# A change to a kernel

A Trainium2 kernel in Tile for eight cores. Each change is traced through the code before it is run; then its result is given, and at the end why.

## The inputs

From the reference program:

~~~python
kernel_name = 'mk_hybrid_d1_jaxref_r8_314518'
~~~

The reference program's inputs, by name, type and shape, before any split over the cores:

~~~text
L0_attn_a_x: bfloat16 [1, 2048, 128]
L0_attn_a_W_K: bfloat16 [16, 64, 128]
L0_attn_a_W_Q: bfloat16 [16, 64, 128]
L0_attn_a_W_V: bfloat16 [16, 64, 128]
L0_attn_a_W_O: bfloat16 [128, 1024]
L0_attn_b_w_qkv: bfloat16 [384, 128]
L0_attn_b_b_qkv: bfloat16 [384]
L0_attn_b_w_out: bfloat16 [128, 128]
L0_attn_b_b_out: bfloat16 [128]
L0_ffn_w_red: bfloat16 [128, 16]
L0_ffn_wg: bfloat16 [8, 16]
L0_ffn_w1: bfloat16 [8, 128, 512]
L0_ffn_b1: bfloat16 [8, 512]
L0_ffn_w2: bfloat16 [8, 512, 128]
L0_ffn_b2: bfloat16 [8, 128]
~~~

## The kernel

This version passes the check below. Parts that the changes do not touch are left out, as marked.

~~~python
from contextlib import ExitStack
import concourse.bass as bass
from concourse import mybir
from concourse.kernels.custom_comms.mesh import (
    tile_mesh_allgather_device,
    tile_mesh_alltoall_device,
)
F32 = mybir.dt.float32
BF = mybir.dt.bfloat16
U32 = mybir.dt.uint32
AF = mybir.ActivationFunctionType
ALU = mybir.AluOpType
AX = mybir.AxisListType
CORES = ("core_a", "core_b", "hbm")
GROUPS = [list(range(8))]
def input_shard_spec():
    return {
        "L0_attn_a_W_K": (CORES, None, None),
        "L0_attn_a_W_Q": (CORES, None, None),
        "L0_attn_a_W_V": (CORES, None, None),
    }
def kernel(tc, ins, outs):
    with ExitStack() as ctx:
        _build(ctx, tc, ins, outs)
H = mybir.dt.float16
I32 = mybir.dt.int32
ET = mybir.EngineType
S4_SAFE = (75.0 / 16.0) ** 4
def _build(ctx, tc, ins, outs):
# ... lines 30 to 32 left out
    sb = ctx.enter_context(tc.tile_pool(name="sb", bufs=1))
    wk = ctx.enter_context(tc.tile_pool(name="wk", bufs=3))
    psS = ctx.enter_context(tc.tile_pool(name="psS", bufs=2, space=bass.MemoryType.PSUM))
    psZ = ctx.enter_context(tc.tile_pool(name="psZ", bufs=1, space=bass.MemoryType.PSUM))
    psM = ctx.enter_context(tc.tile_pool(name="psM", bufs=1, space=bass.MemoryType.PSUM))
    psD = ctx.enter_context(tc.tile_pool(name="psD", bufs=1, space=bass.MemoryType.PSUM))
    def s_tile(nm, dt=F32):
        return psS.tile([128, 2, 512 if dt == F32 else 1024], dt, tag="s", name=nm)
    def z_tile(nm):
        return psZ.tile([128, 2, 512], F32, tag="z", name=nm)
    def m_tile(nm, dt=F32):
        return psM.tile([128, 512 if dt == F32 else 1024], dt, tag="m", name=nm)
    def d_tile(nm, dt=F32):
        return psD.tile([128, 512 if dt == F32 else 1024], dt, tag="d", name=nm)
    mm = nc.tensor.matmul
    tr = nc.tensor.transpose
    V = nc.vector
    stt = nc.vector.scalar_tensor_tensor
    nc.scalar.preload_act_table_set("natural_log_exp_and_others")
    xs = sb.tile([128, 16, 128], BF, name="xs")
    xv = x[0, :, :].rearrange("(j b p) d -> j p b d", j=4, p=128)
    wqkv_a = sb.tile([128, 3, 128], BF, name="wqkv_a")
    load = nc.sync.dma_start
    load(out=xs[:, 0:4, :], in_=xv[0])
    for i, nm in enumerate(("L0_attn_a_W_Q", "L0_attn_a_W_K", "L0_attn_a_W_V")):
# ... lines 58 to 60 left out
    wo = sb.tile([128, 8, 128], BF, name="wo")
    load(out=wo[:], in_=ins["L0_attn_a_W_O"].rearrange("m (c f) -> m c f", c=8))
    wred = sb.tile([128, 16], BF, name="wred")
    load(out=wred[:], in_=ins["L0_ffn_w_red"][:, :])
    wg = sb.tile([8, 16], BF, name="wg")
    load(out=wg[:], in_=ins["L0_ffn_wg"][:, :])
    w1r = sb.tile([128, 8, 512], BF, name="w1r")
    w1b = sb.tile([128, 8, 512], BF, name="w1b")
    w2 = sb.tile([128, 8, 4, 128], BF, name="w2")
# ... lines 70 to 76 left out
    xo = sb.tile([128, 2, 128], BF, name="xo")
# ... lines 78 to 82 left out
    b2r = sb.tile([128, 1024], BF, name="b2r")
    wl = sb.tile([128, 3, 128], BF, name="wl")
    load(out=wl[:], in_=ins["L0_attn_b_w_qkv"].rearrange("(c o) d -> o c d", c=3))
    bl = sb.tile([128, 3], BF, name="bl")
    load(out=bl[:], in_=ins["L0_attn_b_b_qkv"].rearrange("(c o) -> o c", c=3))
    wob = sb.tile([128, 128], BF, name="wob")
    load(out=wob[:], in_=ins["L0_attn_b_w_out"][:, :])
    bob = sb.tile([128, 128], BF, name="bob")
    load(out=bob[:], in_=ins["L0_attn_b_b_out"][:].partition_broadcast(128))
    wz = sb.tile([128, 512], BF, name="wz")
    V.memset(wz[:], 0.0)
    idf = sb.tile([128, 128], F32, name="idf")
# ... lines 95 to 97 left out
    idb = sb.tile([128, 128], BF, name="idb")
    idh = sb.tile([128, 128], H, name="idh")
    epsc = sb.tile([128, 1], F32, name="epsc")
    V.memset(epsc[:], 1e-5)
    mhalf = sb.tile([128, 8], F32, name="mhalf")
    V.memset(mhalf[:], -0.5)
    neg1 = sb.tile([128, 1], F32, name="neg1")
    V.memset(neg1[:], -1.0)
    e8 = sb.tile([128, 8], F32, name="e8")
    V.memset(e8[:], 2.718281828459045)
    V.memset(b2r[:], 0.0)
    zsm = sb.tile([128, 32], BF, name="zsm")
    V.memset(zsm[:], 0.0)
    load(out=w1b[0:1, :, :], in_=zsm[:])
    onesf = sb.tile([128, 128], F32, name="onesf")
    V.memset(onesf[:], 1.0)
    caus = sb.tile([128, 2, 128], BF, name="caus")
# ... lines 115 to 117 left out
    VV = sb.tile([128, 16, 2, 65], H, name="VV")
    nc.gpsimd.memset(VV[:, :, :, 64:65], 1.0)
    wT = sb.tile([128, 3, 128], BF, name="wT")
    xT = sb.tile([128, 2048], H, name="xT")
    QT = sb.tile([128, 2048], H, name="QT")
    KT = sb.tile([128, 2048], H, name="KT")
    def prep_stats(js):
        n = 4 * len(js)
        nm = "".join(map(str, js))
        st = wk.tile([128, n, 6], F32, tag=f"st{n}", name=f"st{nm}_{len(recv)}")
        s = wk.tile([128, 4, n], F32, tag=f"lns{n}", name=f"lns{nm}_{len(recv)}")
        r = wk.tile([128, 2, n], F32, tag=f"lnr{n}", name=f"lnr{nm}_{len(recv)}")
        d, v = s[:, 0, :], s[:, 1, :]
        def bn(k):
            V.bn_stats(out=st[:, k, :], in_=xs[:, 4 * js[0] + k, :])
        def small(fast):
            V.tensor_sub(d, st[:, :, 1], st[:, :, 4])
            V.tensor_add(v, st[:, :, 2], st[:, :, 5])
            V.tensor_add(s[:, 3, :], st[:, :, 1], st[:, :, 4])
            stt(out=d, in0=d, scalar=32.0, in1=d, op0=ALU.mult, op1=ALU.mult)
            V.tensor_add(v, v, d)
            if fast:
                nc.scalar.activation(s[:, 2, :], v, AF.Ln, scale=1.0 / 128, bias=epsc[:])
                nc.scalar.activation(r[:, 0, :], s[:, 2, :], AF.Exp, scale=-0.5)
            else:
                V.tensor_scalar(out=s[:, 2, :], in0=v, scalar1=1.0 / 128, scalar2=1e-5, op0=ALU.mult, op1=ALU.add)
                nc.gpsimd.tensor_tensor(out=r[:, 0, :], in0=s[:, 2, :], in1=mhalf[:, 0:n], op=ALU.pow)
        def nmr():
            stt(out=r[:, 1, :], in0=s[:, 3, :], scalar=-0.5, in1=r[:, 0, :], op0=ALU.mult, op1=ALU.mult)
        return r, bn, small, nmr
    def prep_apply(j, r, k0, engs):
        xn = wk.tile([128, 4, 128], H, tag="xn", name=f"xn{j}_{len(recv)}")
        for b in range(4):
            if engs[b] is nc.scalar:
                nc.scalar.activation(xn[:, b, :], xs[:, 4 * j + b, :], AF.Identity, scale=r[:, 0, k0 + b : k0 + b + 1],
                                     bias=r[:, 1, k0 + b : k0 + b + 1])
            else:
                engs[b].tensor_scalar(out=xn[:, b, :], in0=xs[:, 4 * j + b, :], scalar1=r[:, 0, k0 + b : k0 + b + 1],
                                      scalar2=r[:, 1, k0 + b : k0 + b + 1], op0=ALU.mult, op1=ALU.add)
        return xn
    def prep_xT(j, xn, mk):
        pt = mk(f"pt{j}_{len(recv)}", H)
        for b in range(4):
            tr(pt[:, 128 * b : 128 * b + 128], xn[:, b, :], idh[:])
        yield
        V.tensor_copy(xT[:, 512 * j : 512 * j + 512], pt[:, 0:512])
    def prep_qk(j, i, dst, mk, copies):
        cs = slice(512 * j, 512 * j + 512)
        pq = mk(f"pqk{j}_{i}_{len(recv)}")
        mm(pq[:], wT[:, i, :], xT[:, cs], start=True, stop=True)
        yield
        for eng, lo, hi in copies:
            (eng.copy if eng is nc.scalar else eng.tensor_copy)(dst[:, 512 * j + lo : 512 * j + hi], pq[:, lo:hi])
    def prep_v(j, mk):
        pv = mk(f"pv{j}_{len(recv)}")
        for b in range(4):
            mm(pv[:, 128 * b : 128 * b + 128], xT[:, 512 * j + 128 * b : 512 * j + 128 * b + 128], wT[:, 2, :],
               start=True, stop=True, skip_group_check=True)
        yield
        V.tensor_copy(VV[:, 4 * j : 4 * j + 4, :, 0:64], pv[:].rearrange("p (b h e) -> p b h e", b=4, h=2))
    def run(gen):
        try:
            while True:
                next(gen)
        except StopIteration as e:
            return e.value
    def s1_tile(nm, dt=F32):
        return s_tile(nm, dt)[:, 0, :]
    def prep(j, mk):
        r, bn, small, nmr = prep_stats((j,))
        for k in range(4):
            bn(k)
        small(True)
        nmr()
        run(prep_xT(j, prep_apply(j, r, 0, [V] * 4), mk))
        run(prep_qk(j, 0, QT, mk, [(V, 0, 512)]))
        run(prep_qk(j, 1, KT, mk, [(V, 0, 512)]))
        run(prep_v(j, mk))
    recv = []
    send = [sb.tile([128, 512], H, name=f"send{j}") for j in range(4)]
    def slow_attention(send2):
# ... lines 199 to 202 left out
        cneg = sb.tile([128, 128], F32, name="cneg")
        V.tensor_scalar(out=cneg[:], in0=pcm[:, 0:128], scalar1=-1.0, scalar2=1e30, op0=ALU.add, op1=ALU.mult)
        for j in range(4):
            zn = wk.tile([128, 4, 2, 64], H, tag="zn", bufs=2, name=f"szn{j}")
            for q4 in range(4):
                qb = 4 * j + q4
                for h in range(2):
                    hr_ = slice(64 * h, 64 * h + 64)
                    S = wk.tile([128, 2048], F32, tag="sS", bufs=1, name=f"sS{qb}_{h}")
# ... lines 212 to 219 left out
                    mxs = wk.tile([128, 3], F32, tag="mxs", name=f"smx{qb}_{h}")
                    V.tensor_reduce(out=mxs[:, 0:1], in_=S[:, 0:n], axis=AX.X, op=ALU.max)
                    V.tensor_scalar(out=mxs[:, 1:2], in0=mxs[:, 0:1], scalar1=-0.125, scalar2=None, op0=ALU.mult)
                    P = wk.tile([128, 2048], BF, tag="sP", bufs=1, name=f"sP{qb}_{h}")
# ... lines 224 to 226 left out
                    for kb in range(qb + 1):
                        pp = m_tile(f"spp{qb}_{h}_{kb}", BF)
                        tr(pp[:, 0:128], P[:, 128 * kb : 128 * kb + 128], idb[:])
                        PT = wk.tile([128, 128], BF, tag="sPT", bufs=2, name=f"sPT{qb}_{h}_{kb}")
# ... lines 231 to 239 left out
    def exchange(j, src, stream):
        rv = sb.tile([128, 8, 64], H, name="recv" + stream)
        tile_mesh_alltoall_device(tc, rv[:], src[:].rearrange("p (s t) -> p s t", s=8),
                                  replica_groups=GROUPS, stream=stream)
        recv.append(rv)
    ZW = 80
    off = (0, ZW - 65)
    vflat = VV[:].rearrange("p k h e -> p k (h e)")
    units = [(j, kb) for j in range(4) for kb in range(4 * j + 4)]
    Ss, Ps, zs, norms = {}, {}, {}, []
    def score(i):
        j, kb = units[i]
        c0 = max(0, kb - 4 * j)
        w = 512 - 128 * c0
        S = Ss[i] = s_tile(f"S{i}")
        for h in range(2):
            mm(S[:, h, 0:w], KT[64 * h : 64 * h + 64, 128 * kb : 128 * kb + 128],
               QT[64 * h : 64 * h + 64, 512 * j + 128 * c0 : 512 * j + 512], start=True, stop=True)
    def soft(i):
        j, kb = units[i]
        c0 = max(0, kb - 4 * j)
        w = 512 - 128 * c0
        P = Ps[i] = wk.tile([128, 2, 512], BF, tag="P", bufs=5, name=f"P{i}")
        nc.scalar.activation(P[:, :, 0:w], Ss.pop(i)[:, :, 0:w], AF.Exp, scale=0.125)
        if kb >= 4 * j:
            V.tensor_mul(P[:, :, 0:128], P[:, :, 0:128], caus[:])
    def values(i):
        j, kb = units[i]
        c0 = max(0, kb - 4 * j)
        if kb == 0:
            zs[j] = z_tile(f"z{j}")
        z, P = zs[j], Ps.pop(i)
        for h in range(2):
            for qb in range(c0, 4):
                mm(z[:, h, ZW * qb : ZW * qb + ZW], P[:, h, 128 * (qb - c0) : 128 * (qb - c0) + 128],
                   vflat[:, kb, (130 - ZW) * h : (130 - ZW) * h + ZW], start=(kb == 0 and qb == 0), stop=(kb == 4 * j + qb), skip_group_check=True)
        if kb == 4 * j + 3:
            norms.append(normalise(j))
    def normalise(j):
        zv = zs[j][:, :, 0 : 4 * ZW].rearrange("p h (q e) -> p h q e", q=4)
        rl = wk.tile([128, 2, 4], F32, tag="rl", name=f"rl{j}")
        for h in range(2):
            V.reciprocal(rl[:, h, :], zv[:, h, :, off[h] + 64])
        zn = wk.tile([128, 4, 2, 64], H, tag="zn", bufs=2, name=f"zn{j}")
# ... lines 284 to 288 left out
        for qb in range(4):
            tr(pz[:, 128 * qb : 128 * qb + 128], zn[:, qb].rearrange("p h e -> p (h e)"), idh[:])
        yield
        V.tensor_copy(send[j][:], pz[:, 0:512])
        exchange(j, send[j], f"a{j}")
    def step(gens, n=1):
        for _ in range(n):
            while gens:
                try:
                    next(gens[0])
                    break
                except StopIteration:
                    gens.pop(0)
    badi = sb.tile([128, 1], I32, name="badi")
    def flag_g():
        Mh = sb.tile([128, 2, 128], BF, name="Mh")
        for h in range(2):
            pm = m_tile(f"pm{h}")
            mm(pm[:, 0:128], wqkv_a[64 * h : 64 * h + 64, 0, :], wqkv_a[64 * h : 64 * h + 64, 1, :], start=True,
               stop=True)
            yield
            V.tensor_copy(Mh[:, h, :], pm[:, 0:128])
            yield
        pm2 = m_tile("pm2")
        for h in range(2):
            mm(pm2[:, 128 * h : 128 * h + 128], Mh[:, h, :], Mh[:, h, :], start=True, stop=True,
               skip_group_check=True)
        yield
        sqc = sb.tile([128, 256], F32, name="sqc")
        sqj = sb.tile([128, 2, 128], F32, name="sqj")
        sq4 = sb.tile([128, 2], F32, name="sq4")
        V.tensor_copy(sqc[:], pm2[:, 0:256])
        V.tensor_mul(sqj[:].rearrange("p a b -> p (a b)"), sqc[:], sqc[:])
        V.tensor_reduce(out=sq4[:], in_=sqj[:], axis=AX.X, op=ALU.add)
        yield
        pm3 = m_tile("pm3")
        mm(pm3[:, 0:2], onesf[:], sq4[:], start=True, stop=True)
        yield
        badf = sb.tile([128, 2], F32, name="badf")
        badm = sb.tile([128, 1], F32, name="badm")
        V.tensor_scalar(out=badf[:], in0=pm3[:, 0:2], scalar1=S4_SAFE, scalar2=0.0, op0=ALU.is_lt, op1=ALU.is_equal)
        V.tensor_reduce(out=badm[:], in_=badf[:], axis=AX.X, op=ALU.max)
        badg = sb.tile([128, 8, 1], F32, name="badg")
        tile_mesh_allgather_device(tc, badg[:], badm[:], "R p f -> S p R f", replica_groups=GROUPS, stream="bad")
        yield
        flags.append(badg)
    flags = []
    c64 = sb.tile([128, 64], H, name="c64")
    nc.gpsimd.memset(c64[:], 1.0)
# ... lines 338 to 341 left out
    hm = sb.tile([128, 16], F32, name="hm")
# ... lines 343 to 347 left out
    hr = sb.tile([128, 4], F32, name="hr")
    V.tensor_reduce(out=hr[:], in_=hm[:].rearrange("p (g i) -> p i g", i=4), axis=AX.X, op=ALU.add)
    row0 = sb.tile([128, 128], BF, name="row0")
    nc.gpsimd.memset(row0[:], 0.0)
    nc.gpsimd.memset(row0[0:1, :], 1.0)
    iota8 = sb.tile([128, 8], F32, name="iota8")
    nc.gpsimd.iota(iota8[:], pattern=[[1, 8]], base=0, channel_multiplier=0, allow_small_or_imprecise_dtypes=True)
    W1 = sb.tile([128, 8, 512], H, name="W1")
    def w1_g():
        for e in range(8):
            nc.gpsimd.tensor_tensor(out=W1[:, e, :], in0=w1r[:, e, :], in1=w1b[:, e, :], op=ALU.subtract)
            yield
    load(out=b2r[0:1, :], in_=ins["L0_ffn_b2"].rearrange("e d -> (e d)").unsqueeze(0))
    xnt = {}
    for nm in ("m1b0", "lb0", "m2b0", "m1b1", "lb1", "m2b1"):
        xnt[nm] = sb.tile([128, 128], F32, name="xn_" + nm)
        nc.gpsimd.memset(xnt[nm][:, 0:1], 1.0)
    va2 = []
    for b in range(2):
        va = sb.tile([128, 2, 16, 9], H, name=f"va{b}")
# ... lines 368 to 371 left out
    before = sb.tile([128, 8, 8], F32, name="before")
# ... lines 373 to 375 left out
    Wm = sb.tile([128, 2, 9, 2], F32, name="Wm")
# ... lines 377 to 382 left out
    sta = [sb.tile([128, 9, 18], F32, name=f"sta{b}") for b in range(2)]
    for b in range(2):
        nc.gpsimd.memset(sta[b][:, 8, :], 0.0)
    woT = sb.tile([128, 8, 128], BF, name="woT")
    G = sb.tile([128, 8], F32, name="G")
    wlT = sb.tile([128, 4, 128], H, name="wlT")
    def out_w():
        for hf in range(2):
            po = m_tile(f"po{hf}", BF)
            for c in range(4):
                tr(po[:, 128 * c : 128 * c + 128], wo[:, 4 * hf + c, :], idb[:])
            yield
            V.tensor_copy(woT[:, 4 * hf : 4 * hf + 4, :].rearrange("p a b -> p (a b)"), po[:, 0:512])
            yield
    def gate_w():
        pg = m_tile("pg", BF)
        tr(pg[0:16, 0:128], wred[:], idb[:])
        yield
        wredT = sb.tile([16, 128], F32, name="wredT")
        V.tensor_copy(wredT[:], pg[0:16, 0:128])
        wredC = sb.tile([16, 128], F32, name="wredC")
        V.tensor_scalar(out=wredC[:], in0=wredT[:], scalar1=wredT[:, 0:1], scalar2=None, op0=ALU.subtract)
        wgf = sb.tile([8, 16], F32, name="wgf")
        sq = sb.tile([8, 16], F32, name="sq")
        nw = sb.tile([8, 2], F32, name="nw")
        V.tensor_copy(wgf[:], wg[:])
        V.tensor_mul(sq[:], wgf[:], wgf[:])
        V.tensor_reduce(out=nw[:, 0:1], in_=sq[:], axis=AX.X, op=ALU.add)
        V.tensor_scalar_max(nw[:, 0:1], nw[:, 0:1], 1e-8)
        nc.gpsimd.tensor_tensor(out=nw[:, 1:2], in0=nw[:, 0:1], in1=mhalf[0:8, 0:1], op=ALU.pow)
        yield
        yield
        V.tensor_scalar(out=wgf[:], in0=wgf[:], scalar1=nw[:, 1:2], scalar2=None, op0=ALU.mult)
        yield
        pg2 = m_tile("pg2")
        tr(pg2[0:16, 0:8], wgf[:], idf[0:8, 0:8])
        yield
        wgT = sb.tile([16, 8], F32, name="wgT")
        V.tensor_copy(wgT[:], pg2[0:16, 0:8])
        yield
        pg3 = m_tile("pg3")
        mm(pg3[:, 0:8], wredC[:], wgT[:], start=True, stop=True)
        yield
        V.tensor_copy(G[:], pg3[:, 0:8])
        yield
    def lin_w():
        wl2 = sb.tile([128, 3, 128], H, name="wl2")
        wlc = sb.tile([128, 3], F32, name="wlc")
        V.tensor_copy(wlc[:], wl[:, :, 0])
        for c in range(3):
            V.tensor_scalar(out=wl2[:, c, :], in0=wl[:, c, :], scalar1=wlc[:, c : c + 1], scalar2=None,
                            op0=ALU.subtract)
        V.tensor_scalar_add(wl2[:, 0:2, 0], bl[:, 0:2], 1.0)
        V.tensor_copy(wl2[:, 2:3, 0], bl[:, 2:3])
        wobh = sb.tile([128, 128], H, name="wobh")
        V.tensor_copy(wobh[:], wob[:])
        yield
        pl = m_tile("pl", H)
        for c in range(3):
            tr(pl[:, 128 * c : 128 * c + 128], wl2[:, c, :], idh[:])
        tr(pl[:, 384:512], wobh[:], idh[:])
        yield
        V.tensor_copy(wlT[:].rearrange("p a b -> p (a b)"), pl[:, 0:512])
        yield
    pfx = ""
    def out_proj(b, mk):
        pa = mk(pfx + f"pa{b}")
        for j in (2 * b, 2 * b + 1):
            p0 = 64 * (j % 2)
            for c in range(8):
                mm(pa[p0 : p0 + 64, 0:128], recv[j][:, c, :], woT[:, c, :], start=(c == 0), stop=(c == 7),
                   skip_group_check=True)
            yield
        x1 = sb.tile([128, 128], F32, name=pfx + f"x1_{b}")
        V.tensor_add(x1[:], pa[:, 0:128], xo[:, b, :])
        return x1[:]
    def norm(src, nm, mk):
        xn = xnt[nm[-4:] if nm[-4:] in xnt else nm[-3:]]
        st = wk.tile([128, 6], F32, tag="st1", name=pfx + nm + "st")
        ag = wk.tile([128, 4], F32, tag="ag1", name=pfx + nm + "ag")
        V.bn_stats(out=st[:], in_=src)
        V.bn_aggr(out=ag[:, 0:2], in_=st[:])
        V.tensor_scalar_add(ag[:, 2:3], ag[:, 1:2], 1e-5)
        nc.gpsimd.tensor_tensor(out=ag[:, 3:4], in0=ag[:, 2:3], in1=mhalf[:, 0:1], op=ALU.pow)
        yield
        V.tensor_scalar(out=xn[:, 1:128], in0=src[:, 1:128], scalar1=ag[:, 0:1], scalar2=ag[:, 3:4],
                        op0=ALU.subtract, op1=ALU.mult)
        yield
        t = mk(nm + "xT")
        tr(t[:, 0:128], xn[:], idf[:])
        yield
        xb = wk.tile([128, 128], H, tag="xb" + nm[-2:], name=pfx + nm + "xb")
        V.tensor_copy(xb[:], t[:, 0:128])
        return t, xb
    def gate(t, nm, copy):
        xf = wk.tile([128, 128], F32, tag="xf", name=pfx + nm + "xf")
        copy(xf[:], t[:, 0:128])
        yield
        lg = t[:, 128:136]
        mm(lg, xf[:], G[:], start=True, stop=True, skip_group_check=True)
        mx = wk.tile([128, 8], F32, tag="mx", name=pfx + nm + "mx")
        ix = wk.tile([128, 8], U32, tag="ix", name=pfx + nm + "ix")
        u = wk.tile([128, 8], F32, tag="u", name=pfx + nm + "u")
        eu = wk.tile([128, 8], F32, tag="eu", name=pfx + nm + "eu")
        sm = wk.tile([128, 3], F32, tag="sm", name=pfx + nm + "sm")
        g = wk.tile([128, 8], F32, tag="g", name=pfx + nm + "g")
        oh = wk.tile([128, 8], H, tag="oh", name=pfx + nm + "oh")
        yield
        V.max(out=mx[:], in_=lg)
        V.tensor_scalar(out=u[:], in0=lg, scalar1=mx[:, 0:1], scalar2=None, op0=ALU.subtract)
        nc.gpsimd.tensor_tensor(out=eu[:], in0=e8[:], in1=u[:], op=ALU.pow)
        V.max_index(out=ix[:], in_max=mx[:], in_values=lg)
        V.tensor_copy(sm[:, 0:1], ix[:, 0:1])
        V.tensor_scalar(out=oh[:], in0=iota8[:], scalar1=sm[:, 0:1], scalar2=None, op0=ALU.is_equal)
        yield "oh", oh
        V.tensor_reduce(out=sm[:, 1:2], in_=eu[:], axis=AX.X, op=ALU.add)
        V.reciprocal(sm[:, 2:3], sm[:, 1:2])
        V.tensor_scalar(out=g[:], in0=oh[:], scalar1=sm[:, 2:3], scalar2=None, op0=ALU.mult)
        return oh, g
    def accumulate(acc, y, g, e, nm, dst):
        if dst is None:
            na = wk.tile([128, 128], F32, tag="acc" + nm[-2:], name=f"{nm}acc{e}")
            dst = na[:]
        stt(out=dst, in0=y, scalar=g[:, e : e + 1], in1=acc, op0=ALU.mult, op1=ALU.add)
        return dst
    def moe_masked(src, nm, mk, dst):
        t, xb = (yield from norm(src, nm, mk))
        oh, g = yield from gate(t, nm, V.tensor_copy)
        xm = sb.tile([128, 8, 128], H, name=pfx + nm + "xm")
        for hf in range(2):
            bc = mk(f"{nm}bc{hf}")
            for i in range(4):
                e = 4 * hf + i
                mm(bc[:, 128 * i : 128 * i + 128], oh[:, e : e + 1].to_broadcast([128, 128]), idh[:],
                   start=True, stop=True, skip_group_check=True)
            yield
            V.tensor_mul(xm[:, 4 * hf : 4 * hf + 4, :], bc[:].rearrange("p (e t) -> p e t", e=4),
                         xb[:].unsqueeze(1).to_broadcast([128, 4, 128]))
            yield
        hp = mk(nm + "h")
        for f in range(4):
            if f:
                yield
            for e in range(8):
                mm(hp[:, 128 * f : 128 * f + 128], W1[:, e, 128 * f : 128 * f + 128], xm[:, e, :],
                   start=(f == 0 and e == 0), stop=(e == 7), skip_group_check=True)
        hs = wk.tile([128, 512], H, tag="hm", bufs=1, name=pfx + nm + "hs")
        yield
        nc.scalar.activation(hs[:], hp[:], AF.Gelu)
        yield
        acc = src
        for eg in range(2):
            y = mk(f"{nm}y{eg}")
            mm(y[:], row0[:], b2r[:, 512 * eg : 512 * eg + 512], start=True, stop=False, skip_group_check=True)
            for f in range(4):
                mm(y[:].rearrange("p (e d) -> p e d", e=4), hs[:, 128 * f : 128 * f + 128],
                   w2[:, 4 * eg : 4 * eg + 4, f, :], start=False, stop=(f == 3), skip_group_check=True)
                if f % 2:
                    yield
            for i in range(4):
                e = 4 * eg + i
                acc = accumulate(acc, y[:, 128 * i : 128 * i + 128], g, e, nm, dst if e == 7 else None)
                if i % 2:
                    yield
        return acc
    def moe_dense(src, nm, mk, dst):
        t, xb = yield from norm(src, nm, mk)
        zt = z_tile(nm + "y")
        for eg in range(2):
            mm(zt[:, eg, :], row0[:], b2r[:, 512 * eg : 512 * eg + 512], start=True, stop=False,
               skip_group_check=True)
        hps = []
        for pr in range(4):
            hp = s_tile(f"{nm}h{pr}")
            for i in range(2):
                for f in range(4):
                    mm(hp[:, i, 128 * f : 128 * f + 128], W1[:, 2 * pr + i, 128 * f : 128 * f + 128], xb[:],
                       start=True, stop=True, skip_group_check=True)
            hps.append(hp)
            if pr == 0:
                oh, g = yield from gate(t, nm, nc.scalar.copy)
        acc = src
        for pr in range(4):
            hs = wk.tile([128, 2, 512], H, tag="hd", name=f"{nm}hs{pr}")
            nc.scalar.activation(hs[:], hps[pr][:], AF.Gelu)
            for i in range(2):
                e = 2 * pr + i
                y = zt[:, e // 4, 128 * (e % 4) : 128 * (e % 4) + 128]
                for f in range(4):
                    mm(y, hs[:, i, 128 * f : 128 * f + 128], w2[:, e, f, :], start=False, stop=(f == 3),
                       skip_group_check=True)
                acc = accumulate(acc, y, g, e, nm, dst if e == 7 else None)
        return acc
    def lin_attn(b, x2, mk, mk2, scores):
        nm = f"{pfx}lb{b}"
        t0, xb = yield from norm(x2, nm, mk)
        x2b = sb.tile([128, 128], F32, name=pfx + f"x2b{b}")
        nc.gpsimd.tensor_tensor(out=x2b[:], in0=x2, in1=bob[:], op=ALU.add)
# ... lines 581 to 585 left out
        E = sb.tile([128, 384], F32, name=pfx + nm + "E")
        kt = sb.tile([128, 128], H, name=pfx + nm + "kt")
        qkT = sb.tile([128, 2, 128], H, name=pfx + nm + "qkT")
# ... lines 589 to 595 left out
        stt(out=kt[:], in0=E[:, 256:384], scalar=1.0, in1=t[:, 256:384], op0=ALU.min, op1=ALU.max)
        stt(out=qkT[:].rearrange("p a b -> p (a b)"), in0=E[:, 0:256], scalar=1.0, in1=t[:, 0:256],
            op0=ALU.min, op1=ALU.max)
        yield
        pst = mk(nm + "pst")
        mm(pst[:, 0:288], kt[:], va[:].rearrange("p g h e -> p (g h e)"), start=True, stop=True)
        stm = sb.tile([128, 2, 16, 9], F32, name=pfx + nm + "stm")
        st = sb.tile([128, 2, 9], F32, name=pfx + nm + "st_")
        V.tensor_mul(stm[:], pst[:, 0:288].rearrange("p (g h e) -> p g h e", g=2, h=16),
                     hm[:].unsqueeze(1).unsqueeze(3).to_broadcast([128, 2, 16, 9]))
        V.tensor_reduce(out=st[:], in_=stm[:].rearrange("p g h e -> p g e h"), axis=AX.X, op=ALU.add)
        tile_mesh_allgather_device(tc, sta[b][:, 0:8, :], st[:].rearrange("p g e -> p (g e)"), "R p f -> S p R f",
                                   replica_groups=GROUPS, stream=pfx + f"st{b}")
        yield
        Qx = sb.tile([128, 4, 128], H, name=pfx + nm + "Qx")
        for i in range(4):
            V.tensor_scalar(out=Qx[:, i, :], in0=qkT[:, 0, :], scalar1=hr[:, i : i + 1], scalar2=None, op0=ALU.mult)
        A = sb.tile([128, 16, 64], BF, name=pfx + nm + "A")
        for rgs, view in scores(nm):
            yield
            for k, rg in enumerate(rgs):
                gs = slice(32 * rg, 32 * rg + 32)
                for par in range(2):
                    ts = slice(64 * par, 64 * par + 64)
                    mm(view[64 * par : 64 * par + 64, k, 0:256], qkT[gs, 1, ts], Qx[gs, :, ts],
                       start=True, stop=True, skip_group_check=True, tile_position=(32 * rg, 64 * par))
            n = len(rgs)
            V.tensor_mul(A[:, 4 * rgs[0] : 4 * rgs[0] + 4 * n, :].rearrange("p (k i) t -> p k i t", k=n),
                         view[:, :, 0:256].rearrange("p k (i t) -> p k i t", t=64),
                         c64[:].unsqueeze(1).unsqueeze(1).to_broadcast([128, n, 4, 64]))
        yield
        pc = mk(nm + "pc")
        for par in range(2):
            for h in range(16):
                mm(pc[64 * par : 64 * par + 64, 9 * h : 9 * h + 9], A[:, h, :], va[:, par, h, :],
                   start=(h == 0), stop=False, skip_group_check=True)
        yield
        sw = sb.tile([128, 2, 18, 9], F32, name=pfx + nm + "sw")
# ... lines 634 to 636 left out
        pre = sb.tile([128, 2, 9], F32, name=pfx + nm + "pre")
        V.tensor_reduce(out=pre[:], in_=sw[:].rearrange("p a c e -> p a e c"), axis=AX.X, op=ALU.add)
        Sx = sb.tile([128, 2, 16, 9], BF, name=pfx + nm + "Sx")
        V.tensor_mul(Sx[:], pre[:].unsqueeze(2).to_broadcast([128, 2, 16, 9]),
                     hm[:].unsqueeze(1).unsqueeze(3).to_broadcast([128, 2, 16, 9]))
        for par in range(2):
            mm(pc[64 * par : 64 * par + 64, 0:144], qkT[:, 0, 64 * par : 64 * par + 64],
               Sx[:, par].rearrange("p h e -> p (h e)"), start=False, stop=True, skip_group_check=True)
        yield
        den = sb.tile([128, 16], F32, name=pfx + nm + "den")
        rden = sb.tile([128, 16], F32, name=pfx + nm + "rden")
        cx = sb.tile([128, 128], H, name=pfx + nm + "cx")
# ... lines 649 to 656 left out
        cxT = sb.tile([128, 128], H, name=pfx + nm + "cxT")
        V.tensor_copy(cxT[:], pct[:, 0:128])
        yield
        pob = mk(nm + "pob")
        mm(pob[:, 0:128], cxT[:], wlT[:, 3, :], start=True, stop=True)
        x3 = sb.tile([128, 128], F32, name=pfx + nm + "x3")
        V.tensor_add(x3[:], pob[:, 0:128], x2b[:])
        return x3[:]
    def scores_d(nm):
        for rg in range(4):
            t = d_tile(f"{nm}pS{rg}")
            yield (rg,), t[:].unsqueeze(1)
    def scores_s(nm):
        for pr in range(2):
            t = s_tile(f"{nm}pS{pr}")
            yield (2 * pr, 2 * pr + 1), t
    def finish(b, x4):
        fin = sb.tile([128, 8, 128], BF, name=pfx + f"fin{b}")
        tile_mesh_allgather_device(tc, fin[:], x4, "R p f -> S p R f", replica_groups=GROUPS, stream=pfx + f"fin{b}")
        ov = out[0, 1024 * b : 1024 * b + 1024, :].rearrange("(g c t) d -> g t c d", g=2, c=8)
        for g in range(2):
            (nc.sync if g == 0 else nc.scalar).dma_start(out=ov[g], in_=fin[64 * g : 64 * g + 64])
    def carry():
        V.tensor_reduce(out=sta[1][:, 8, 0:9], in_=sta[0][:].rearrange("p c (g e) -> p e c g", g=2), axis=AX.XY,
                        op=ALU.add)
    x4 = [sb.tile([128, 128], BF, name=f"x4_{b}") for b in range(2)]
    def chain_a():
        nmr23()
        xn2 = prep_apply(2, r23, 0, [V] * 4)
        xn3 = prep_apply(3, r23, 4, [nc.gpsimd] * 4)
        yield
        for j, xn in ((2, xn2), (3, xn3)):
            for gen in (prep_xT(j, xn, d_tile), prep_qk(j, 0, QT, d_tile, [(V, 0, 512)]),
                        prep_qk(j, 1, KT, d_tile, [(V, 0, 512)]), prep_v(j, d_tile)):
                yield from gen
                yield
        x1 = yield from out_proj(0, d_tile)
        out0.append((yield from moe_masked(x1, "m1b0", d_tile, None)))
    def chain_b():
        yield from prep_qk(1, 1, KT, m_tile, [(V, 0, 512)])
        yield
        yield
        yield
        yield from prep_v(1, m_tile)
        yield
        for gen in (out_w(), gate_w(), lin_w(), flag_g()):
            yield from gen
            yield
    out0 = []
    def warm(n):
        t = z_tile(f"warm{len(warms)}")
        warms.append(n)
        for _ in range(n):
            mm(t[:, 0, :], wz[:, 0:128], wz[:], start=True, stop=True, skip_group_check=True)
    warms = []
    with tc.manual_schedule(engines={ET.PE, ET.Activation, ET.DVE, ET.Pool}):
# ... lines 713 to 716 left out
        r23, bn23, small23, nmr23 = prep_stats((2, 3))
# ... lines 718 to 749 left out
        warm(1)
        run(prep_qk(1, 0, QT, m_tile, [(nc.scalar, 0, 512)]))
        for k in range(4):
            bn23(k)
        soft(2)
        score(3)
        values(0)
        for k in range(4, 8):
            bn23(k)
        soft(3)
        score(4)
        small23(True)
        values(1)
        ca, cb, cw = [chain_a()], [chain_b()], [w1_g()]
        N = len(units)
        for i in range(4, N):
            soft(i)
            if i + 1 < N:
                score(i + 1)
            values(i - 2)
            step(norms)
            if i < 36:
                step(ca)
            step(cb)
            if i >= 5:
                step(cw)
        values(N - 2)
        values(N - 1)
        run(norms[0])
        while cb:
            step(cb)
        while ca:
            step(ca)
    x3 = run(lin_attn(0, out0[0], d_tile, d_tile, scores_d))
    V.tensor_reduce(out=badi[0:1, :], in_=flags[0][0:1].rearrange("p a b -> p (a b)"), axis=AX.X, op=ALU.max)
    carry()
    y1 = run(out_proj(1, m_tile))
    y2 = run(moe_dense(y1, "m1b1", m_tile, None))
    run(moe_masked(x3, "m2b0", d_tile, x4[0][:]))
    finish(0, x4[0][:])
    y3 = run(lin_attn(1, y2, m_tile, s1_tile, scores_s))
    run(moe_dense(y3, "m2b1", m_tile, x4[1][:]))
    finish(1, x4[1][:])
    bad = nc.values_load(badi[0:1, 0:1], engines=[ET.PE, ET.Activation, ET.DVE, ET.Pool, ET.SP], min_val=0, max_val=1)
    with tc.If(bad > 0):
        send2 = [sb.tile([128, 512], H, name=f"slow_send{j}") for j in range(4)]
        slow_attention(send2)
        recv.clear()
        pfx = "slow_"
        for j in range(4):
            exchange(j, send2[j], f"slow_a{j}")
        x3 = run(lin_attn(0, run(moe_masked(run(out_proj(0, d_tile)), "m1b0", d_tile, None)), d_tile, d_tile, scores_d))
        carry()
        y3 = run(lin_attn(1, run(moe_masked(run(out_proj(1, d_tile)), "m1b1", d_tile, None)), d_tile, d_tile, scores_d))
        for b, v in enumerate((x3, y3)):
            run(moe_masked(v, f"m2b{b}", d_tile, x4[b][:]))
            finish(b, x4[b][:])
~~~

## The check

Each version is built for the chip and then run in the instruction-level simulator with its race detector on. The run must end, and the outputs must be finite and agree with the reference within bounds. A version can fail by a data race, a semaphore race, a deadlock, NaN or inf, wrong values, a read of memory that it has not written, or a refusal by the build. The simulator fills memory that was never written with NaN and refuses most reads of bytes that still belong to an earlier tile. Tile gives a tile its slot at its first write; tiles of one tag take their slots in the order in which the code first writes them, while other ready work may be reordered; a deadlock over slots is found when the kernel is built.

## Change 1, to the kernel above

~~~diff
--- before.py
+++ after.py
@@ -25,6 +25,7 @@
 H = mybir.dt.float16
 I32 = mybir.dt.int32
 ET = mybir.EngineType
+PLAN = "c"
 S4_SAFE = (75.0 / 16.0) ** 4
 def _build(ctx, tc, ins, outs):
     nc = tc.nc
@@ -291,14 +292,13 @@
         yield
         V.tensor_copy(send[j][:], pz[:, 0:512])
         exchange(j, send[j], f"a{j}")
-    def step(gens, n=1):
-        for _ in range(n):
-            while gens:
-                try:
-                    next(gens[0])
-                    break
-                except StopIteration:
-                    gens.pop(0)
+    def step(gens):
+        while gens:
+            try:
+                return next(gens[0])
+            except StopIteration:
+                gens.pop(0)
+        return 1
     badi = sb.tile([128, 1], I32, name="badi")
     def flag_g():
         Mh = sb.tile([128, 2, 128], BF, name="Mh")
@@ -308,7 +308,7 @@
                stop=True)
             yield
             V.tensor_copy(Mh[:, h, :], pm[:, 0:128])
-            yield
+            yield 1
         pm2 = m_tile("pm2")
         for h in range(2):
             mm(pm2[:, 128 * h : 128 * h + 128], Mh[:, h, :], Mh[:, h, :], start=True, stop=True,
@@ -320,7 +320,7 @@
         V.tensor_copy(sqc[:], pm2[:, 0:256])
         V.tensor_mul(sqj[:].rearrange("p a b -> p (a b)"), sqc[:], sqc[:])
         V.tensor_reduce(out=sq4[:], in_=sqj[:], axis=AX.X, op=ALU.add)
-        yield
+        yield 1
         pm3 = m_tile("pm3")
         mm(pm3[:, 0:2], onesf[:], sq4[:], start=True, stop=True)
         yield
@@ -330,7 +330,7 @@
         V.tensor_reduce(out=badm[:], in_=badf[:], axis=AX.X, op=ALU.max)
         badg = sb.tile([128, 8, 1], F32, name="badg")
         tile_mesh_allgather_device(tc, badg[:], badm[:], "R p f -> S p R f", replica_groups=GROUPS, stream="bad")
-        yield
+        yield 1
         flags.append(badg)
     flags = []
     c64 = sb.tile([128, 64], H, name="c64")
@@ -393,15 +393,8 @@
                 tr(po[:, 128 * c : 128 * c + 128], wo[:, 4 * hf + c, :], idb[:])
             yield
             V.tensor_copy(woT[:, 4 * hf : 4 * hf + 4, :].rearrange("p a b -> p (a b)"), po[:, 0:512])
-            yield
+            yield 1
     def gate_w():
-        pg = m_tile("pg", BF)
-        tr(pg[0:16, 0:128], wred[:], idb[:])
-        yield
-        wredT = sb.tile([16, 128], F32, name="wredT")
-        V.tensor_copy(wredT[:], pg[0:16, 0:128])
-        wredC = sb.tile([16, 128], F32, name="wredC")
-        V.tensor_scalar(out=wredC[:], in0=wredT[:], scalar1=wredT[:, 0:1], scalar2=None, op0=ALU.subtract)
         wgf = sb.tile([8, 16], F32, name="wgf")
         sq = sb.tile([8, 16], F32, name="sq")
         nw = sb.tile([8, 2], F32, name="nw")
@@ -410,22 +403,29 @@
         V.tensor_reduce(out=nw[:, 0:1], in_=sq[:], axis=AX.X, op=ALU.add)
         V.tensor_scalar_max(nw[:, 0:1], nw[:, 0:1], 1e-8)
         nc.gpsimd.tensor_tensor(out=nw[:, 1:2], in0=nw[:, 0:1], in1=mhalf[0:8, 0:1], op=ALU.pow)
-        yield
-        yield
+        yield 1
+        pg = m_tile("pg", BF)
+        tr(pg[0:16, 0:128], wred[:], idb[:])
+        yield
+        wredT = sb.tile([16, 128], F32, name="wredT")
+        V.tensor_copy(wredT[:], pg[0:16, 0:128])
+        yield 1
+        wredC = sb.tile([16, 128], F32, name="wredC")
+        V.tensor_scalar(out=wredC[:], in0=wredT[:], scalar1=wredT[:, 0:1], scalar2=None, op0=ALU.subtract)
         V.tensor_scalar(out=wgf[:], in0=wgf[:], scalar1=nw[:, 1:2], scalar2=None, op0=ALU.mult)
-        yield
+        yield 1
         pg2 = m_tile("pg2")
         tr(pg2[0:16, 0:8], wgf[:], idf[0:8, 0:8])
         yield
         wgT = sb.tile([16, 8], F32, name="wgT")
         V.tensor_copy(wgT[:], pg2[0:16, 0:8])
-        yield
+        yield 1
         pg3 = m_tile("pg3")
         mm(pg3[:, 0:8], wredC[:], wgT[:], start=True, stop=True)
         yield
         V.tensor_copy(G[:], pg3[:, 0:8])
-        yield
-    def lin_w():
+        yield 1
+    def lin_w(mk):
         wl2 = sb.tile([128, 3, 128], H, name="wl2")
         wlc = sb.tile([128, 3], F32, name="wlc")
         V.tensor_copy(wlc[:], wl[:, :, 0])
@@ -437,7 +437,7 @@
         wobh = sb.tile([128, 128], H, name="wobh")
         V.tensor_copy(wobh[:], wob[:])
         yield
-        pl = m_tile("pl", H)
+        pl = mk("pl", H)
         for c in range(3):
             tr(pl[:, 128 * c : 128 * c + 128], wl2[:, c, :], idh[:])
         tr(pl[:, 384:512], wobh[:], idh[:])
@@ -464,7 +464,7 @@
         V.bn_aggr(out=ag[:, 0:2], in_=st[:])
         V.tensor_scalar_add(ag[:, 2:3], ag[:, 1:2], 1e-5)
         nc.gpsimd.tensor_tensor(out=ag[:, 3:4], in0=ag[:, 2:3], in1=mhalf[:, 0:1], op=ALU.pow)
-        yield
+        yield "pow"
         V.tensor_scalar(out=xn[:, 1:128], in0=src[:, 1:128], scalar1=ag[:, 0:1], scalar2=ag[:, 3:4],
                         op0=ALU.subtract, op1=ALU.mult)
         yield
@@ -494,20 +494,17 @@
         V.max_index(out=ix[:], in_max=mx[:], in_values=lg)
         V.tensor_copy(sm[:, 0:1], ix[:, 0:1])
         V.tensor_scalar(out=oh[:], in0=iota8[:], scalar1=sm[:, 0:1], scalar2=None, op0=ALU.is_equal)
-        yield "oh", oh
-        V.tensor_reduce(out=sm[:, 1:2], in_=eu[:], axis=AX.X, op=ALU.add)
-        V.reciprocal(sm[:, 2:3], sm[:, 1:2])
-        V.tensor_scalar(out=g[:], in0=oh[:], scalar1=sm[:, 2:3], scalar2=None, op0=ALU.mult)
-        return oh, g
-    def accumulate(acc, y, g, e, nm, dst):
-        if dst is None:
-            na = wk.tile([128, 128], F32, tag="acc" + nm[-2:], name=f"{nm}acc{e}")
-            dst = na[:]
-        stt(out=dst, in0=y, scalar=g[:, e : e + 1], in1=acc, op0=ALU.mult, op1=ALU.add)
-        return dst
+        def weights():
+            V.tensor_reduce(out=sm[:, 1:2], in_=eu[:], axis=AX.X, op=ALU.add)
+            V.reciprocal(sm[:, 2:3], sm[:, 1:2])
+            V.tensor_scalar(out=g[:], in0=oh[:], scalar1=sm[:, 2:3], scalar2=None, op0=ALU.mult)
+            return g
+        return oh, weights
     def moe_masked(src, nm, mk, dst):
-        t, xb = (yield from norm(src, nm, mk))
-        oh, g = yield from gate(t, nm, V.tensor_copy)
+        t, xb = yield from norm(src, nm, mk)
+        yield
+        oh, weights = yield from gate(t, nm, V.tensor_copy)
+        yield
         xm = sb.tile([128, 8, 128], H, name=pfx + nm + "xm")
         for hf in range(2):
             bc = mk(f"{nm}bc{hf}")
@@ -519,18 +516,18 @@
             V.tensor_mul(xm[:, 4 * hf : 4 * hf + 4, :], bc[:].rearrange("p (e t) -> p e t", e=4),
                          xb[:].unsqueeze(1).to_broadcast([128, 4, 128]))
             yield
+        g = weights()
         hp = mk(nm + "h")
         for f in range(4):
-            if f:
-                yield
             for e in range(8):
                 mm(hp[:, 128 * f : 128 * f + 128], W1[:, e, 128 * f : 128 * f + 128], xm[:, e, :],
                    start=(f == 0 and e == 0), stop=(e == 7), skip_group_check=True)
+            yield
         hs = wk.tile([128, 512], H, tag="hm", bufs=1, name=pfx + nm + "hs")
-        yield
         nc.scalar.activation(hs[:], hp[:], AF.Gelu)
-        yield
-        acc = src
+        yield "gelu"
+        halves = [sb.tile([128, 128], F32, name=f"{pfx}{nm}half{i}") for i in range(2)]
+        accs = [src, None]
         for eg in range(2):
             y = mk(f"{nm}y{eg}")
             mm(y[:], row0[:], b2r[:, 512 * eg : 512 * eg + 512], start=True, stop=False, skip_group_check=True)
@@ -541,37 +538,71 @@
                     yield
             for i in range(4):
                 e = 4 * eg + i
-                acc = accumulate(acc, y[:, 128 * i : 128 * i + 128], g, e, nm, dst if e == 7 else None)
-                if i % 2:
-                    yield
-        return acc
+                yi, ge, k = y[:, 128 * i : 128 * i + 128], g[:, e : e + 1], i % 2
+                if accs[k] is None:
+                    V.tensor_scalar(out=halves[k][:], in0=yi, scalar1=ge, scalar2=None, op0=ALU.mult)
+                else:
+                    stt(out=halves[k][:], in0=yi, scalar=ge, in1=accs[k], op0=ALU.mult, op1=ALU.add)
+                accs[k] = halves[k][:]
+            yield
+        if dst is None:
+            dst = sb.tile([128, 128], F32, name=f"{pfx}{nm}o")[:]
+        V.tensor_add(dst, accs[0], accs[1])
+        return dst
     def moe_dense(src, nm, mk, dst):
         t, xb = yield from norm(src, nm, mk)
         zt = z_tile(nm + "y")
-        for eg in range(2):
-            mm(zt[:, eg, :], row0[:], b2r[:, 512 * eg : 512 * eg + 512], start=True, stop=False,
-               skip_group_check=True)
         hps = []
-        for pr in range(4):
+        def hidden(pr):
             hp = s_tile(f"{nm}h{pr}")
             for i in range(2):
                 for f in range(4):
                     mm(hp[:, i, 128 * f : 128 * f + 128], W1[:, 2 * pr + i, 128 * f : 128 * f + 128], xb[:],
                        start=True, stop=True, skip_group_check=True)
             hps.append(hp)
-            if pr == 0:
-                oh, g = yield from gate(t, nm, nc.scalar.copy)
+        gt = gate(t, nm, V.tensor_copy)
+        next(gt)
+        hidden(0)
+        yield
+        next(gt)
+        hidden(1)
+        hss = []
+        def act(pr):
+            hs = wk.tile([128, 2, 512], H, tag="hd", bufs=4, name=f"{nm}hs{pr}")
+            nc.scalar.activation(hs[:], hps[pr][:], AF.Gelu)
+            hss.append(hs)
+        act(0)
+        oh, weights = run(gt)
+        yield
+        for eg in range(2):
+            mm(zt[:, eg, :], row0[:], b2r[:, 512 * eg : 512 * eg + 512], start=True, stop=False,
+               skip_group_check=True)
+        act(1)
+        hidden(2)
+        yield
+        act(2)
+        g = weights()
         acc = src
         for pr in range(4):
-            hs = wk.tile([128, 2, 512], H, tag="hd", name=f"{nm}hs{pr}")
-            nc.scalar.activation(hs[:], hps[pr][:], AF.Gelu)
+            if pr == 1:
+                hidden(3)
+                act(3)
             for i in range(2):
                 e = 2 * pr + i
                 y = zt[:, e // 4, 128 * (e % 4) : 128 * (e % 4) + 128]
                 for f in range(4):
-                    mm(y, hs[:, i, 128 * f : 128 * f + 128], w2[:, e, f, :], start=False, stop=(f == 3),
+                    mm(y, hss[pr][:, i, 128 * f : 128 * f + 128], w2[:, e, f, :], start=False, stop=(f == 3),
                        skip_group_check=True)
-                acc = accumulate(acc, y, g, e, nm, dst if e == 7 else None)
+            yield
+            for i in range(2):
+                e = 2 * pr + i
+                y = zt[:, e // 4, 128 * (e % 4) : 128 * (e % 4) + 128]
+                if e == 7 and dst is not None:
+                    na = dst
+                else:
+                    na = wk.tile([128, 128], F32, tag="acc" + nm[-2:], name=f"{pfx}{nm}acc{e}")[:]
+                stt(out=na, in0=y, scalar=g[:, e : e + 1], in1=acc, op0=ALU.mult, op1=ALU.add)
+                acc = na
         return acc
     def lin_attn(b, x2, mk, mk2, scores):
         nm = f"{pfx}lb{b}"
@@ -599,6 +630,8 @@
         yield
         pst = mk(nm + "pst")
         mm(pst[:, 0:288], kt[:], va[:].rearrange("p g h e -> p (g h e)"), start=True, stop=True)
+        yield
+        Qx = sb.tile([128, 4, 128], H, name=pfx + nm + "Qx")
         stm = sb.tile([128, 2, 16, 9], F32, name=pfx + nm + "stm")
         st = sb.tile([128, 2, 9], F32, name=pfx + nm + "st_")
         V.tensor_mul(stm[:], pst[:, 0:288].rearrange("p (g h e) -> p g h e", g=2, h=16),
@@ -606,10 +639,9 @@
         V.tensor_reduce(out=st[:], in_=stm[:].rearrange("p g h e -> p g e h"), axis=AX.X, op=ALU.add)
         tile_mesh_allgather_device(tc, sta[b][:, 0:8, :], st[:].rearrange("p g e -> p (g e)"), "R p f -> S p R f",
                                    replica_groups=GROUPS, stream=pfx + f"st{b}")
-        yield
-        Qx = sb.tile([128, 4, 128], H, name=pfx + nm + "Qx")
         for i in range(4):
             V.tensor_scalar(out=Qx[:, i, :], in0=qkT[:, 0, :], scalar1=hr[:, i : i + 1], scalar2=None, op0=ALU.mult)
+        yield "st"
         A = sb.tile([128, 16, 64], BF, name=pfx + nm + "A")
         for rgs, view in scores(nm):
             yield
@@ -620,6 +652,7 @@
                     mm(view[64 * par : 64 * par + 64, k, 0:256], qkT[gs, 1, ts], Qx[gs, :, ts],
                        start=True, stop=True, skip_group_check=True, tile_position=(32 * rg, 64 * par))
             n = len(rgs)
+            yield
             V.tensor_mul(A[:, 4 * rgs[0] : 4 * rgs[0] + 4 * n, :].rearrange("p (k i) t -> p k i t", k=n),
                          view[:, :, 0:256].rearrange("p k (i t) -> p k i t", t=64),
                          c64[:].unsqueeze(1).unsqueeze(1).to_broadcast([128, n, 4, 64]))
@@ -629,7 +662,9 @@
             for h in range(16):
                 mm(pc[64 * par : 64 * par + 64, 9 * h : 9 * h + 9], A[:, h, :], va[:, par, h, :],
                    start=(h == 0), stop=False, skip_group_check=True)
-        yield
+        yield "prefix"
+        if b:
+            carry()
         sw = sb.tile([128, 2, 18, 9], F32, name=pfx + nm + "sw")
         V.tensor_mul(sw[:], sta[b][:].rearrange("p c (g e) -> p (c g) e", g=2).unsqueeze(1)
                      .to_broadcast([128, 2, 18, 9]),
@@ -639,6 +674,7 @@
         Sx = sb.tile([128, 2, 16, 9], BF, name=pfx + nm + "Sx")
         V.tensor_mul(Sx[:], pre[:].unsqueeze(2).to_broadcast([128, 2, 16, 9]),
                      hm[:].unsqueeze(1).unsqueeze(3).to_broadcast([128, 2, 16, 9]))
+        yield
         for par in range(2):
             mm(pc[64 * par : 64 * par + 64, 0:144], qkT[:, 0, 64 * par : 64 * par + 64],
                Sx[:, par].rearrange("p h e -> p (h e)"), start=False, stop=True, skip_group_check=True)
@@ -659,6 +695,7 @@
         yield
         pob = mk(nm + "pob")
         mm(pob[:, 0:128], cxT[:], wlT[:, 3, :], start=True, stop=True)
+        yield
         x3 = sb.tile([128, 128], F32, name=pfx + nm + "x3")
         V.tensor_add(x3[:], pob[:, 0:128], x2b[:])
         return x3[:]
@@ -675,12 +712,13 @@
         tile_mesh_allgather_device(tc, fin[:], x4, "R p f -> S p R f", replica_groups=GROUPS, stream=pfx + f"fin{b}")
         ov = out[0, 1024 * b : 1024 * b + 1024, :].rearrange("(g c t) d -> g t c d", g=2, c=8)
         for g in range(2):
-            (nc.sync if g == 0 else nc.scalar).dma_start(out=ov[g], in_=fin[64 * g : 64 * g + 64])
+            (nc.scalar if b and g else nc.sync).dma_start(out=ov[g], in_=fin[64 * g : 64 * g + 64])
     def carry():
         V.tensor_reduce(out=sta[1][:, 8, 0:9], in_=sta[0][:].rearrange("p c (g e) -> p e c g", g=2), axis=AX.XY,
                         op=ALU.add)
     x4 = [sb.tile([128, 128], BF, name=f"x4_{b}") for b in range(2)]
     def chain_a():
+        yield
         nmr23()
         xn2 = prep_apply(2, r23, 0, [V] * 4)
         xn3 = prep_apply(3, r23, 4, [nc.gpsimd] * 4)
@@ -690,19 +728,27 @@
                         prep_qk(j, 1, KT, d_tile, [(V, 0, 512)]), prep_v(j, d_tile)):
                 yield from gen
                 yield
+        yield from lin_w(d_tile)
         x1 = yield from out_proj(0, d_tile)
-        out0.append((yield from moe_masked(x1, "m1b0", d_tile, None)))
+        x2 = yield from moe_masked(x1, "m1b0", d_tile, None)
+        x3 = yield from lin_attn(0, x2, d_tile, d_tile, scores_d)
+        x4_ = yield from moe_masked(x3, "m2b0", d_tile, x4[0][:])
+        finish(0, x4_)
     def chain_b():
         yield from prep_qk(1, 1, KT, m_tile, [(V, 0, 512)])
-        yield
-        yield
-        yield
+        yield 1
+        yield 1
+        yield 1
         yield from prep_v(1, m_tile)
-        yield
-        for gen in (out_w(), gate_w(), lin_w(), flag_g()):
+        yield 1
+        for gen in (out_w(), gate_w(), flag_g()):
             yield from gen
-            yield
-    out0 = []
+    def chain_c():
+        y1 = yield from out_proj(1, m_tile)
+        y2 = yield from moe_dense(y1, "m1b1", m_tile, None)
+        y3 = yield from lin_attn(1, y2, m_tile, s1_tile, scores_s)
+        y4 = yield from moe_dense(y3, "m2b1", m_tile, x4[1][:])
+        finish(1, y4)
     def warm(n):
         t = z_tile(f"warm{len(warms)}")
         warms.append(n)
@@ -749,47 +795,55 @@
         score(2)
         warm(1)
         run(prep_qk(1, 0, QT, m_tile, [(nc.scalar, 0, 512)]))
-        for k in range(4):
-            bn23(k)
         soft(2)
         score(3)
         values(0)
-        for k in range(4, 8):
+        for k in range(4):
             bn23(k)
         soft(3)
         score(4)
-        small23(True)
+        for k in range(4, 8):
+            bn23(k)
         values(1)
+        small23(False)
         ca, cb, cw = [chain_a()], [chain_b()], [w1_g()]
         N = len(units)
+        todo = [2, 3]
+        clean = 1
         for i in range(4, N):
             soft(i)
+            todo.append(i)
             if i + 1 < N:
                 score(i + 1)
-            values(i - 2)
-            step(norms)
-            if i < 36:
-                step(ca)
-            step(cb)
+            while len(todo) > 2:
+                v = todo.pop(0)
+                values(v)
+                if units[v][1] == 4 * units[v][0] + 3:
+                    break
+            if norms:
+                if clean:
+                    step(norms)
+                else:
+                    clean = step(cb)
+            else:
+                clean = step(cb)
+            step(ca)
             if i >= 5:
                 step(cw)
-        values(N - 2)
-        values(N - 1)
-        run(norms[0])
-        while cb:
-            step(cb)
-        while ca:
+        for v in todo:
+            values(v)
+        for gens in (cb, norms):
+            while gens:
+                step(gens)
+        V.tensor_reduce(out=badi[0:1, :], in_=flags[0][0:1].rearrange("p a b -> p (a b)"), axis=AX.X, op=ALU.max)
+        cc = [chain_c()]
+        order = {"a": ca, "c": cc}
+        for ch in PLAN:
+            assert order[ch], ch
+            step(order[ch])
+        while ca or cc:
+            step(cc)
             step(ca)
-    x3 = run(lin_attn(0, out0[0], d_tile, d_tile, scores_d))
-    V.tensor_reduce(out=badi[0:1, :], in_=flags[0][0:1].rearrange("p a b -> p (a b)"), axis=AX.X, op=ALU.max)
-    carry()
-    y1 = run(out_proj(1, m_tile))
-    y2 = run(moe_dense(y1, "m1b1", m_tile, None))
-    run(moe_masked(x3, "m2b0", d_tile, x4[0][:]))
-    finish(0, x4[0][:])
-    y3 = run(lin_attn(1, y2, m_tile, s1_tile, scores_s))
-    run(moe_dense(y3, "m2b1", m_tile, x4[1][:]))
-    finish(1, x4[1][:])
     bad = nc.values_load(badi[0:1, 0:1], engines=[ET.PE, ET.Activation, ET.DVE, ET.Pool, ET.SP], min_val=0, max_val=1)
     with tc.If(bad > 0):
         send2 = [sb.tile([128, 512], H, name=f"slow_send{j}") for j in range(4)]
@@ -799,7 +853,6 @@
         for j in range(4):
             exchange(j, send2[j], f"slow_a{j}")
         x3 = run(lin_attn(0, run(moe_masked(run(out_proj(0, d_tile)), "m1b0", d_tile, None)), d_tile, d_tile, scores_d))
-        carry()
         y3 = run(lin_attn(1, run(moe_masked(run(out_proj(1, d_tile)), "m1b1", d_tile, None)), d_tile, d_tile, scores_d))
         for b, v in enumerate((x3, y3)):
             run(moe_masked(v, f"m2b{b}", d_tile, x4[b][:]))
~~~

### Trace

1. Hunks in diff order.
 - `PLAN = "c"`: a Python constant.
 - `step`: one advance per call; returns the yielded value, or 1 when the list is empty.
 - `flag_g`, `out_w`, `gate_w`: `yield 1` where no m tile is open; `gate_w` reordered (tag m, `nw`, `wredT`, `wredC`, `wgf`, `G`).
 - `lin_w(mk)`: `pl` moves from tag m to the caller's tag (d).
 - `norm`, `gate`: yield labels; `weights()` defers `sm`, `g`.
 - `moe_masked`: `halves[0..1]` accumulators, optional output tile.
 - `moe_dense`: s tiles interleaved with Gelu, tag hd with bufs=4, z tile seeded later.
 - `lin_attn`: more yields, `Qx` earlier, `carry()` inside when `b` is 1.
 - `finish`: DMA queue choice.
 - `chain_a`: an extra first yield, `lin_w(d_tile)`, then the rest of batch half 0. `chain_c`: batch half 1.
 - `chain_b`: `yield 1` labels, `lin_w` gone.
 - Main loop: `todo`, `clean`, with `cb` and `norms` now alternatives; tail inside the manual schedule; `carry()` removed from the slow path.

2. The `todo` loop. It starts as `[2, 3]`; i=4 appends 4, and `while len(todo) > 2` pops 2. i=5 pops 3, i=6 pops 4, i=10 pops 8. Each trip adds one and pops one, so `values(i - 2)` still runs and the `break` never changes anything. At the end 38 and 39 are flushed by `for v in todo`. The values schedule equals the old one.

3. Steps of `cb`. The yields of `chain_b` in order are: y1 (None) after the KT matmul for j=1; y2 (1) after the KT copy; y3 (1); y4 (1); y5 (None) after the `prep_v(1)` matmuls; y6 (1) after `V.tensor_copy(VV[:, 4 * j : 4 * j + 4, :, 0:64], ...)` with j=1; then `out_w` and onward.
 Trips:
 - i=4: `values(2)`, `norms` empty, y1, clean None.
 - i=5: `values(3)` has units[3] = (0,3), so `norms.append(normalise(0))`; `clean` is None, so `clean = step(cb)` gives y2 and clean 1.
 - i=6: `norms` non-empty and clean, so only `step(norms)`; `cb` does not move.
 - i=7: `normalise` has at least the printed `yield` before `V.tensor_copy(send[j][:], pz[:, 0:512])`, so it still needs this trip; `cb` does not move.
 With only that one yield, i=8 gives y3, i=9 y4, i=10 y5, i=11 y6. A yield among the left-out lines of `normalise` would make each later.

4. Question: does anything need y6 earlier? `values(8)` runs at i=10, before that trip's `step(cb)`. units[8] is (1,4), so it reads `vflat[:, kb, ...]` with kb=4, which is VV block 4. Writers of VV: the memset of column `64:65`, and `prep_v(j)` for blocks 4j to 4j+3. Block 4, columns 0:64, comes only from `prep_v(1)`, whose only printed caller is `chain_b`. Its copy is traced at i=11 at the earliest, after the read at i=10. Tile therefore sees no earlier write to wait for; it records a write after read and lets the matmul go first.
 In the old loop `step(norms)` and `step(cb)` both ran each trip: y1 at 4, y5 at 8, y6's copy at 9, one trip before `values(8)`. The new alternation costs two trips or more and there was only one to spare.

5. Consequence. The moving operand is `(130 - ZW) * h` to that plus 80 elements of block 4: for h=0 columns 0..79, of which only column 64 is written; for h=1 columns 50..129, of which 64 and 129 are. The rest is NaN fill. VV is an `sb` tile with its own slot, so no earlier tile owns the bytes. P in unit 8 is finite, and a product with NaN gives NaN in z1. `normalise(1)` carries it to `send[1]`, the exchange, `out_proj`, and the outputs. `values(9)` reads block 5 at i=11, also before y6 in that trip, and is unwritten too.

6. KT for j=1: `score(8)` runs at i=7, and the copy is traced at i=5. That use is in order. QT for j=2 is copied by `chain_a` at i=9 and read by `score(12)` at i=11; VV block 8 is copied at i=13 and read at i=22. Those hold.

7. Slots of tag z. `values(4)` at i=6 first writes z1, while the reads of z0 in `normalise(0)` are traced later in i=6. Does this lock? The PE matmul waits for VectorE; VectorE's earlier work is y2's copy and chain_a's `nmr23`/`prep_apply`, whose inputs need no later PE instruction. The reciprocals need only `values(3)`. As far as the printed lines show it is a stall, no cycle. Some lines of `normalise` are left out.

8. Tag m. `norms` steps only when `clean` is truthy, and the labelled yields stand after the copies out of `po`, `pg`, `pg2`, `pg3`, `pm`, `pm2` and `pm3`. No m tile of `cb` is open when a normalise starts.

9. Tag s in `moe_dense`: h0, h1, act0, act1, h2, act2, then h3 (slot of h1, read by act1), act3. In order with two slots. The four `hd` buffers match four `hs` tiles. The seeds `start=True` on `zt` precede all accumulating matmuls, and each half of `zt` has its own bank, so no later clear touches it; the Trainium skill's PSUM page says a first matmul clears the bits of the whole bank.

10. `moe_masked`: `accs[1]` starts None and is first written by `tensor_scalar`, so `halves[1]` is written before it is read. One PSUM input per VectorE operation. `weights()` is called before `g` is used in both MoEs.

11. `G` for gate m1b0: with a three-step normalise, y18 falls at i=30 and the matmul reading `G` at i=32; a shorter normalise moves y18 earlier. `woT` is ready by about i=19 against `out_proj` at i=25. `recv[0]` and `recv[1]` are appended before that. `flags[0]` is filled once `cb` is drained. `carry()` in `chain_c` follows `chain_a`'s gather in trace order, because `chain_a` is far ahead. `PLAN` finds `cc` non-empty.

12. Weighing. The read of VV block 4 at i=10 before the copy into its columns 0:64 at i=11 or later is fixed by the Python trip count and the tile's dependence order, so it holds on every schedule. The memory carries the NaN fill, so the forecast is that NaN appears in z1 and everything behind it; the same fault could be named a read of unwritten memory. The slot stall of step 7 is only possible trouble and ranks below.

Verdict before the run: it produces NaN or inf (chance of passing: 6 in 100).

### Result

The version read memory that it had not written, or went out of bounds.

~~~text
concourse.bass_interp.WorkerFailure: Worker process crashed during simulation: 1 (exit code 1), 2 (exit code 1), 3 (exit code 1), 4 (exit code 1), 5 (exit code 1), 6 (exit code 1), 7 (exit code 1), 8 (exit code 1)
Worker 1 raised RuntimeError: Attempt to read data for sbuf tensor VV_186 (id: 31) accessed memory that's partially uninitialized
(The other workers' errors are in this exception's `raised`, and on stderr.)
~~~

## Trying a fix

Steps 3 to 5 found it. The message names `VV_186`, partially uninitialized: `values(8)` at i=10 reads block 4, which `prep_v(1)` fills later. The repair must trace that copy before i=10; the prologue already holds `xT` block 1 and `wT`, and leaves the `norms` alternation as it was at j=0.

~~~diff
--- before.py
+++ after.py
@@ -740,6 +740,4 @@
         yield 1
         yield 1
-        yield from prep_v(1, m_tile)
-        yield 1
         for gen in (out_w(), gate_w(), flag_g()):
             yield from gen
@@ -796,4 +794,5 @@
         warm(1)
         run(prep_qk(1, 0, QT, m_tile, [(nc.scalar, 0, 512)]))
+        run(prep_v(1, m_tile))
         soft(2)
         score(3)
~~~

VV blocks 4 to 7 are now written before the loop, so no trip count can put `values(8)` ahead of them. The m tile of `prep_v(1)` waits only for the ScalarE copy of QT, which needs no later PE work. `chain_b` runs two steps shorter, so `woT` and `G` come no later than before. The remaining risk is a slot cycle at a shifted trip or a second fault that the first one hid; both look small. Chance of passing: 85 in 100.

The patched version passed the check.

The run confirms that tracing `prep_v(1)` before the loop removes the refused read; the patched version was not run on a chip. The patch cures the fault by moving `prep_v(1)` out of the loop's trips. The rest of the change stays. Putting `prep_v(1)` first in `chain_b`, with no yield between it and `prep_qk`, would be another place, which was not run: its copy falls at i=5, and the `KT` copy at i=6, ahead of `score(8)` at i=7. With a `yield 1` between them, `normalise(0)` would take its turns from i=6 and the `KT` copy would fall at i=9 or later, after `score(8)`.

## Why change 1 failed

Tile orders accesses as they are traced, so a write traced later cannot feed a read traced before it. Here program order is the order in which the Python trips advance the generators. Before the change each trip stepped both lists, which put the copy into `VV` one trip ahead of its first reader. After it `cb` stands still while `normalise(0)` is stepped, so the copy falls at i=11 or later, behind `values(8)` at i=10. No chip was run; the same order would hold there, so the matmul would take whatever bytes block 4 held.

The trace in hindsight. The cause was reached, but not the reported outcome. Steps 3 and 4 decided it.

Step 4 is false in "there was only one to spare": the copy stood at i=9 and `values(8)` precedes `step(cb)` at i=10, so no trip was to spare.

Step 12 is false in "the forecast is that NaN appears in z1": the simulator stopped at the read of `VV_186`, before any NaN could spread. Step 5 is false for the same reason in "`normalise(1)` carries it to `send[1]`": the refused read left no NaN to carry.

The deciding counts hold: `values(8)` at i=10, and the copy at i=11 with a one-yield normalise. `G` at i=30 holds with three steps. The last two depend on the left-out lines of `normalise`.

The first result settles that the build did not refuse the kernel, so the doubt about tag z in step 7 produced no deadlock at build. The patched version leaves the turn-taking rule alone and passed as well.

To carry over. When interleaved generators change from stepping together to taking turns, recount the trip at which each producer's copy is traced against the first traced read, here `prep_v(1)` against `values(8)`, including the order inside the trip.
